# A change to a kernel

A Trainium2 kernel in Tile for eight cores. Each change is traced through the code before it is run; then its result is given, and at the end why.

## The kernel

This version passes the check below. Parts that the changes do not touch are left out, as marked.

~~~python
from contextlib import ExitStack
from concourse import bass, mybir
import concourse.tile as tile
from concourse.masks import make_identity
FP = mybir.dt.float32
BF = mybir.dt.bfloat16
HF = mybir.dt.float16
I32 = mybir.dt.int32
ALU = mybir.AluOpType
ACTF = mybir.ActivationFunctionType
AX = mybir.AxisListType
GROUPS = [list(range(8))]
NEG = -1.0e30
NB = 5
# ... lines 15 to 20 left out
def kernel(tc, ins, outs):
    nc = tc.nc
    V, S, G, T = nc.vector, nc.scalar, nc.gpsimd, nc.tensor
    out = outs[0]
    with (
# ... lines 26 to 35 stand in the diff
        o = 0
        for nm, n in (("L0_tok_shifts", 48), ("L0_tok_slopes", 48), ("L0_tok_ccm", 9),
# ... lines 38 to 51 stand in the diff
        nc.sync.dma_start(out=wdkv[:], in_=ins["L0_attn_W_DKV"].rearrange("(k p) f -> p k f", p=128))
        wuk = cst.tile([128, 2, 256], BF, name="wuk")
        for half in range(2):
            nc.sync.dma_start(out=wuk[64 * half:64 * half + 64, 0, :], in_=ins["L0_attn_W_UK"][:, :])
# ... lines 56 to 91 stand in the diff
                        compare_op=ALU.is_ge, fill=NEG, base=0, channel_multiplier=1)
        cmaskT = cst.tile([128, 2, 128], BF, name="cmaskT")
        G.memset(cmaskT[:], 0.0)
        G.affine_select(out=cmaskT[:], in_=cmaskT[:], pattern=[[0, 2], [1, 128]],
                        compare_op=ALU.is_ge, fill=NEG, base=0, channel_multiplier=-1)
        ut = cst.tile([128, 128], BF, name="ut")
        G.memset(ut[:], 1.0)
        G.affine_select(out=ut[:], in_=ut[:], pattern=[[1, 128]],
                        compare_op=ALU.is_gt, fill=0.0, base=0, channel_multiplier=-1)
        io8 = cst.tile([128, 8], FP, name="io8")
        G.iota(io8[:], [[1, 8]], base=0, channel_multiplier=0, allow_small_or_imprecise_dtypes=True)
        io128 = cst.tile([128, 128], BF, name="io128")
        G.iota(io128[:], [[1, 128]], base=0, channel_multiplier=0, allow_small_or_imprecise_dtypes=True)
        lti = cst.tile([128, 64], FP, name="lti")
        G.iota(lti[:], [[-1, 8], [1, 8]], base=0, channel_multiplier=0, allow_small_or_imprecise_dtypes=True)
        lt = cst.tile([128, 64], FP, name="lt")
# ... lines 108 to 145 stand in the diff
        G.tensor_copy(identh[:], ident[:])
        lowm = cst.tile([128, 1], FP, name="lowm")
        V.tensor_scalar(dm[:, 0:1], dd[:, 0:1], 31, None, op0=ALU.bitwise_and)
        V.tensor_scalar(lowm[:], dm[:, 0:1], 16.0, None, op0=ALU.is_gt)
        l2_ = cst.tile([128, 1], FP, name="l2_")
        V.tensor_scalar(l2_[:], dm[:, 0:1], 0.0, None, op0=ALU.is_equal)
# ... lines 152 to 157 left out
        for c in range(2):
            for k in range(2):
# ... lines 160 to 167 stand in the diff
            tc.psum_pool(name="pg", bufs=2) as pg,
            tc.psum_pool(name="pm_", bufs=2) as pm_,
# ... lines 170 to 182 stand in the diff
                    for c in range(3):
                        for i2 in range(2):
                            i = 2 * ip + i2
                            T.matmul(gp[:, i2 * 512:(i2 + 1) * 512],
# ... lines 187 to 201 stand in the diff
                        for i in range(4):
                            T.matmul(dst[32 * i:32 * i + 32, :], w[:, d * 4 + t, :],
# ... lines 204 to 222 stand in the diff
            st = cst.tile([128, 3, 6], FP, name=nm + "st")
            mv = cst.tile([128, 3, 2], FP, name=nm + "mv")
# ... lines 225 to 232 left out
            xn = cst.tile([128, 3, 256], dtype, name=nm + "xn")
# ... lines 234 to 237 left out
        def transposed(xn, nm):
            xT = cst.tile([128, 2, 384], HF, name=nm + "T")
            tp = B(HF)
            tv = tp[:, 0:768].rearrange("p (k q) -> p k q", k=2)
            for t in range(3):
                for k in range(2):
                    T.transpose(tv[:, k, t * 128:(t + 1) * 128], xn[:, t, k * 128:(k + 1) * 128], identh[:])
            V.tensor_copy(xT[:], tv)
            return xT
# ... lines 247 to 259 stand in the diff
            for n, xx in enumerate((xh, xl)):
                T.matmul(pp[:, 0:384], wd2[:, k].rearrange("p c f -> p (c f)"), xx[:, k, :],
                         start=(k == 0 and n == 0), stop=(k == 1 and n == 1))
        S.copy(cs[:], pp[:, 0:384])
        V.tensor_tensor(cs[64:128, :], pp[64:128, 0:384], cs[64:128, :], op=ALU.subtract)
        q1 = cst.tile([128, 4, 384], HF, name="q1")
# ... lines 266 to 272 stand in the diff
                    T.matmul(pp[:, 0:384], wq[:, k, 4 * g:4 * g + 4].rearrange("p h c d -> p (h c d)"),
                             xx[:, k, :], start=(k == 0 and n == 0), stop=(k == 1 and n == 1))
            S.copy(qh[:, g, :], pp[:, 0:384])
            V.scalar_tensor_tensor(q1[:, g, :], qh[:, g, :], nhi[:], pp[:, 0:384], op0=ALU.mult, op1=ALU.add)
            V.tensor_scalar(qh[:, g, :], qh[:, g, :], lowm[:], None, op0=ALU.mult)
            pk = B()
            T.matmul(pk[:, 0:384], wk_[:, 4 * g:4 * g + 4].rearrange("p h c d -> p (h c d)"), cs[:],
                     start=True, stop=True)
# ... lines 281 to 382 stand in the diff
        lv = lp[:, 0:24].rearrange("p (t e) -> p t e", t=3)
        for t in range(3):
            for k in range(2):
                T.matmul(lv[:, t, :], x2T[:, k, t * 128:(t + 1) * 128], rw[:, k, :],
# ... lines 387 to 391 left out
        for t in range(3):
            V.max(m8[:, t, :], lg[:, t, :])
# ... lines 394 to 443 stand in the diff
        S.activation(ex[:], ex[:], ACTF.Exp)
        sm = cst.tile([128, 3], FP, name="sm")
        V.tensor_reduce(sm[:], ex[:], axis=AX.X, op=ALU.add)
# ... lines 447 to 472 stand in the diff
        ob = cst.tile([128, 8], FP, name="ob")
        V.tensor_reduce(ob[:], o64[:], axis=AX.X, op=ALU.add)
        oend = cst.tile([128, 8], FP, name="oend")
        V.tensor_tensor(oend[:], ob[:], oe[:], op=ALU.add)
        bsel = cst.tile([128, NB, 8], FP, name="bsel")
# ... lines 478 to 487 left out
        V.tensor_copy(ovf[:, NB:NB + 1], oend[:, 7:8])
        ovi = cst.tile([128, NB + 1], I32, name="ovi")
        V.tensor_copy(ovi[:], ovf[:])
        ovp = cst.tile([128, 3, 8], FP, name="ovp")
        V.tensor_scalar(ovp[:], sl_[:], 128.0, 8192.0, op0=ALU.is_lt, op1=ALU.mult)
# ... lines 493 to 540 stand in the diff
                V.tensor_scalar(go[:, 1, t, :], io128[:], pos[:, t:t + 1], wbs[:, t:t + 1],
                                op0=ALU.is_equal, op1=ALU.mult)
            xp = B()
            for k in range(2):
                for t in range(3):
                    T.matmul(xp[:, k * 128:(k + 1) * 128], x2[:, t, k * 128:(k + 1) * 128], go[:, 0, t, :],
# ... lines 547 to 562 stand in the diff
            goT = wrk.tile([128, 384], BF, name="goT", tag="goT", bufs=1)
# ... lines 564 to 571 stand in the diff
            for t in range(3):
                co = B()
                T.matmul(co[:, 0:256], goT[:, t * 128:(t + 1) * 128], yo[:], start=True, stop=True)
# ... lines 575 to 585 stand in the diff
            cc.remote_dma_broadcast_einops(every[:], fin[:], remote_sem=recv, repeat="R p f -> S p R f")
            cc.wait_inc(recv, 16, acquire=[every[:]])
# ... lines 588 to 590 left out
~~~

## The check

Each version is built for the chip and then run in the instruction-level simulator with its race detector on. The run must end, and the outputs must be finite and agree with the reference within bounds. A version can fail by a data race, a semaphore race, a deadlock, NaN or inf, wrong values, a read of memory that it has not written, or a refusal by the build. The simulator fills memory that was never written with NaN and refuses most reads of bytes that still belong to an earlier tile. Tile gives a tile its slot at its first write; tiles of one tag take their slots in the order in which the code first writes them, while other ready work may be reordered; a deadlock over slots is found when the kernel is built.

## Change 1, to the kernel above

~~~diff
--- before.py
+++ after.py
@@ -26,10 +26,6 @@
         tc.sbuf_pool(name="cst", bufs=1) as cst,
         ExitStack() as ctx,
     ):
-        xt = cst.tile([128, 2, 768], BF, name="xt")
-        nc.sync.dma_start(
-            out=xt[:], in_=ins["x"][0].rearrange("(h p) w c -> p h (w c)", p=128)
-        )
         NP = 48 + 48 + 9 + 3 + 3 + 1
         prb = cst.tile([128, NP + 256], BF, name="prb")
         off = {}
@@ -38,14 +34,24 @@
                       ("L0_tok_ccm_bias", 3), ("L0_tok_conv_w", 3), ("L0_tok_conv_b", 1),
                       ("L0_ffn_bias", 256)):
             off[nm] = o
+            o += n
+        def load_param(eng, nm, n):
             ap = ins[nm]
             if len(ap.shape) > 1:
                 ap = ap[tuple(slice(None) for _ in ap.shape)].flatten()
             else:
                 ap = ap[:]
-            eng = nc.gpsimd if nm not in ("L0_tok_ccm", "L0_tok_shifts") else nc.scalar
-            eng.dma_start(out=prb[:, o:o + n], in_=ap.partition_broadcast(128))
-            o += n
+            eng.dma_start(out=prb[:, off[nm]:off[nm] + n], in_=ap.partition_broadcast(128))
+        xt = cst.tile([128, 2, 768], BF, name="xt")
+        load_param(nc.scalar, "L0_tok_ccm", 9)
+        load_param(nc.sync, "L0_tok_shifts", 48)
+        load_param(nc.scalar, "L0_tok_slopes", 48)
+        nc.sync.dma_start(
+            out=xt[:], in_=ins["x"][0].rearrange("(h p) w c -> p h (w c)", p=128)
+        )
+        load_param(nc.scalar, "L0_tok_ccm_bias", 3)
+        load_param(nc.scalar, "L0_tok_conv_w", 3)
+        load_param(nc.scalar, "L0_tok_conv_b", 1)
         txb = cst.tile([128, 256], BF, name="txb")
         nc.sync.dma_start(out=txb[:], in_=ins["txt"][0])
         wdkv = cst.tile([128, 2, 64], BF, name="wdkv")
@@ -56,36 +62,78 @@
             nc.sync.dma_start(out=wuk[64 * half:64 * half + 64, 1, :], in_=ins["L0_attn_W_UV"][:, :])
         wuq = cst.tile([128, 2, 256], BF, name="wuq")
         nc.sync.dma_start(out=wuq[:], in_=ins["L0_attn_W_UQ"].rearrange("(k p) f -> p k f", p=128))
-        wo = cst.tile([128, 2, 256], BF, name="wo")
-        nc.sync.dma_start(out=wo[:], in_=ins["L0_attn_W_O"].rearrange("(k p) f -> p k f", p=128))
+        wo = cst.tile([128, 4, 256], BF, name="wo")
+        G.memset(wo[:], 0.0)
+        for j in range(4):
+            nc.sync.dma_start(out=wo[32 * j:32 * j + 16],
+                              in_=ins["L0_attn_W_O"].rearrange("(g j d) f -> j d g f", g=4, j=4)[j])
         rw = cst.tile([128, 2, 8], BF, name="rw")
         nc.sync.dma_start(out=rw[:], in_=ins["L0_ffn_router_w"].rearrange("(k p) f -> p k f", p=128))
+        load_param(nc.sync, "L0_ffn_bias", 256)
         w1 = cst.tile([128, 8, 2, 1024], BF, name="w1")
         w2 = cst.tile([128, 8, 8, 256], BF, name="w2")
         for e in range(8):
             nc.sync.dma_start(out=w1[:, e], in_=ins["L0_ffn_w1"][e].rearrange("(k p) f -> p k f", p=128))
             nc.sync.dma_start(out=w2[:, e], in_=ins["L0_ffn_w2"][e].rearrange("(k p) f -> p k f", p=128))
-        ident = cst.tile([128, 128], BF, name="ident")
-        make_identity(nc, ident[:])
         dd = cst.tile([128, 128], I32, name="dd")
         G.iota(dd[:], [[1, 128]], base=128, channel_multiplier=-1)
+        pgi = cst.tile([128, 4], I32, name="pgi")
+        G.iota(pgi[:], [[-32, 4]], base=0, channel_multiplier=1)
         dm = cst.tile([128, 128], I32, name="dm")
         V.tensor_scalar(dm[:], dd[:], 31, None, op0=ALU.bitwise_and)
         rep = cst.tile([128, 128], BF, name="rep")
         V.tensor_scalar(rep[:], dm[:], 0.0, None, op0=ALU.is_equal)
-        rowone = cst.tile([128, 1], FP, name="rowone")
-        V.tensor_scalar(rowone[:], dm[:, 16:17], 0.0, None, op0=ALU.is_equal)
-        pgi = cst.tile([128, 4], I32, name="pgi")
-        G.iota(pgi[:], [[-32, 4]], base=0, channel_multiplier=1)
+        ident = cst.tile([128, 128], BF, name="ident")
+        V.tensor_scalar(ident[:], dd[:], 128.0, None, op0=ALU.is_equal)
         pga = cst.tile([128, 4], FP, name="pga")
         pgm = cst.tile([128, 4], FP, name="pgm")
         V.tensor_scalar(pga[:], pgi[:], 0.0, None, op0=ALU.is_ge)
         V.tensor_scalar(pgm[:], pgi[:], 32.0, None, op0=ALU.is_lt)
         V.tensor_tensor(pgm[:], pgm[:], pga[:], op=ALU.mult)
+        prm = cst.tile([128, NP], FP, name="prm")
+        V.tensor_copy(prm[:], prb[:, :NP])
+        def P(nm, a, b):
+            return prm[:, off[nm] + a:off[nm] + b]
+        rcd = cst.tile([128, 9, 128], BF, name="rcd")
+        dcd = cst.tile([128, 9, 128], BF, name="dcd")
+        for d in range(3):
+            for c in range(3):
+                k = c * 3 + d
+                V.tensor_scalar(rcd[:, k, :], rep[:], P("L0_tok_ccm", k, k + 1), None, op0=ALU.mult)
+                S.mul(dcd[:, k, :], ident[:], P("L0_tok_ccm", k, k + 1))
+            if d == 0:
+                sel = cst.tile([128, 2, 12, 4], FP, name="sel")
+                V.tensor_tensor(
+                    sel[:].rearrange("p a b c -> p (a b) c"),
+                    prm[:, 0:96].rearrange("p (a c) -> p a c", c=4),
+                    pgm[:].unsqueeze(1).to_broadcast([128, 24, 4]), op=ALU.mult)
+                shsl = cst.tile([128, 2, 12], FP, name="shsl")
+                V.tensor_reduce(shsl[:].rearrange("p a b -> p (a b)"),
+                                sel[:].rearrange("p a b c -> p (a b) c"), axis=AX.X, op=ALU.add)
+                bcw = cst.tile([128, 3], FP, name="bcw")
+                V.tensor_tensor(bcw[:], P("L0_tok_ccm_bias", 0, 3), P("L0_tok_conv_w", 0, 3), op=ALU.mult)
+                coef = cst.tile([128, 12], FP, name="coef")
+                V.tensor_tensor(coef[:], shsl[:, 0, :], shsl[:, 1, :], op=ALU.mult)
+                V.tensor_tensor(coef[:].rearrange("p (d t) -> p d t", t=4),
+                                coef[:].rearrange("p (d t) -> p d t", t=4),
+                                P("L0_tok_conv_w", 0, 3).unsqueeze(2).to_broadcast([128, 3, 4]), op=ALU.mult)
+                sim = cst.tile([128, 12, 32], BF, name="sim")
+                sin = cst.tile([128, 12, 32], HF, name="sin")
+                V.tensor_tensor(sim[:], rep[:, 0:32].unsqueeze(1).to_broadcast([128, 12, 32]),
+                                shsl[:, 1, :].unsqueeze(2).to_broadcast([128, 12, 32]), op=ALU.mult)
+                V.scalar_tensor_tensor(sin[:], rep[:, 0:32].unsqueeze(1).to_broadcast([128, 12, 32]), -1.0,
+                                       coef[:].unsqueeze(2).to_broadcast([128, 12, 32]),
+                                       op0=ALU.mult, op1=ALU.mult)
+        h = cst.tile([128, 3, 256], FP, name="h")
+        G.tensor_copy(h[:, 2, :], txb[:])
+        rowone = cst.tile([128, 1], FP, name="rowone")
+        V.tensor_scalar(rowone[:], dm[:, 16:17], 0.0, None, op0=ALU.is_equal)
         negi = cst.tile([128, 128], BF, name="negi")
         V.tensor_scalar(negi[:], ident[:], -1.0, None, op0=ALU.mult)
         ones = cst.tile([128, 128], BF, name="ones")
-        V.memset(ones[:], 1.0)
+        G.memset(ones[:], 1.0)
+        onesh = cst.tile([128, 32], HF, name="onesh")
+        G.memset(onesh[:], 1.0)
         cmask = cst.tile([128, 2, 128], BF, name="cmask")
         G.memset(cmask[:], 0.0)
         G.affine_select(out=cmask[:], in_=cmask[:], pattern=[[0, 2], [-1, 128]],
@@ -108,38 +156,6 @@
         V.tensor_scalar(lt[:], lti[:], 0.0, None, op0=ALU.is_lt)
         nhalf = cst.tile([128, 3], FP, name="nhalf")
         V.memset(nhalf[:], -0.5)
-        prm = cst.tile([128, NP], FP, name="prm")
-        V.tensor_copy(prm[:], prb[:, :NP])
-        def P(nm, a, b):
-            return prm[:, off[nm] + a:off[nm] + b]
-        sel = cst.tile([128, 2, 12, 4], FP, name="sel")
-        V.tensor_tensor(
-            sel[:].rearrange("p a b c -> p (a b) c"),
-            prm[:, 0:96].rearrange("p (a c) -> p a c", c=4),
-            pgm[:].unsqueeze(1).to_broadcast([128, 24, 4]), op=ALU.mult)
-        shsl = cst.tile([128, 2, 12], FP, name="shsl")
-        V.tensor_reduce(shsl[:].rearrange("p a b -> p (a b)"),
-                        sel[:].rearrange("p a b c -> p (a b) c"), axis=AX.X, op=ALU.add)
-        coef = cst.tile([128, 2, 12], FP, name="coef")
-        V.tensor_tensor(coef[:, 1, :], shsl[:, 0, :], shsl[:, 1, :], op=ALU.mult)
-        V.tensor_tensor(coef[:, 1, :].rearrange("p (d t) -> p d t", t=4),
-                        coef[:, 1, :].rearrange("p (d t) -> p d t", t=4),
-                        P("L0_tok_conv_w", 0, 3).unsqueeze(2).to_broadcast([128, 3, 4]), op=ALU.mult)
-        sim = cst.tile([128, 12, 32], BF, name="sim")
-        sin = cst.tile([128, 12, 32], HF, name="sin")
-        V.tensor_tensor(sim[:], rep[:, 0:32].unsqueeze(1).to_broadcast([128, 12, 32]),
-                        shsl[:, 1, :].unsqueeze(2).to_broadcast([128, 12, 32]), op=ALU.mult)
-        V.scalar_tensor_tensor(sin[:], rep[:, 0:32].unsqueeze(1).to_broadcast([128, 12, 32]), -1.0,
-                               coef[:, 1, :].unsqueeze(2).to_broadcast([128, 12, 32]),
-                               op0=ALU.mult, op1=ALU.mult)
-        bcw = cst.tile([128, 3], FP, name="bcw")
-        V.tensor_tensor(bcw[:], P("L0_tok_ccm_bias", 0, 3), P("L0_tok_conv_w", 0, 3), op=ALU.mult)
-        dcd = cst.tile([128, 9, 128], BF, name="dcd")
-        for k in range(9):
-            V.tensor_scalar(dcd[:, k, :], ident[:], P("L0_tok_ccm", k, k + 1), None, op0=ALU.mult)
-        rcd = cst.tile([128, 9, 128], BF, name="rcd")
-        for k in range(9):
-            V.tensor_scalar(rcd[:, k, :], rep[:], P("L0_tok_ccm", k, k + 1), None, op0=ALU.mult)
         identf = cst.tile([128, 128], FP, name="identf")
         G.tensor_copy(identf[:], ident[:])
         identh = cst.tile([128, 128], HF, name="identh")
@@ -160,8 +176,6 @@
                 S.mul(wq[:, k, :, c, :], wuq[:, k, :].rearrange("p (h d) -> p h d", d=16), 0.25)
             S.copy(wk_[:, :, c, :], wuk[:, 0, :].rearrange("p (h d) -> p h d", d=16))
             S.copy(wd2[:, :, c, :], wdkv[:])
-        h = cst.tile([128, 3, 256], FP, name="h")
-        G.tensor_copy(h[:, 2, :], txb[:])
         xv = xt[:].rearrange("p h (w c) -> p c h w", c=3)
         with (
             tc.sbuf_pool(name="tk", bufs=3) as tk,
@@ -170,13 +184,8 @@
             tc.psum_pool(name="pn", bufs=1) as pn,
         ):
             nps = pn.tile([128, 512], FP, name="nps")
-            prod = []
-            for d in range(3):
-                gd = pn.tile([128, 512], FP, name="gd")
-                for c in range(3):
-                    T.matmul(gd[:], dcd[:, c * 3 + d, :], xv[:, c], start=(c == 0), stop=(c == 2))
-                gs_ = tk.tile([128, 512], FP, name="gs_", tag="gs_", bufs=2)
-                S.activation(gs_[:], gd[:], ACTF.Identity, bias=bcw[:, d:d + 1], scale=P("L0_tok_conv_w", d, d + 1))
+            gsd, gbd = [], []
+            def gstage(d):
                 gbs = []
                 for ip in range(2):
                     gp = pg.tile([128, 1024], FP, name="gp")
@@ -187,15 +196,27 @@
                                      rcd[32 * i:32 * i + 32, c * 3 + d, :],
                                      xv[32 * i:32 * i + 32, c],
                                      start=(c == 0), stop=(c == 2), tile_position=(32 * i, 0))
-                    gb = tk.tile([128, 1024], HF, name="gb", tag="gb", bufs=3)
+                    gb = tk.tile([128, 1024], HF, name="gb", tag="gb", bufs=4)
                     S.activation(gb[:], gp[:], ACTF.Identity, bias=P("L0_tok_ccm_bias", d, d + 1))
                     gbs.append(gb)
+                gbd.append(gbs)
+                gd = pn.tile([128, 512], FP, name="gd")
+                for c in range(3):
+                    T.matmul(gd[:], dcd[:, c * 3 + d, :], xv[:, c], start=(c == 0), stop=(c == 2))
+                gs_ = tk.tile([128, 512], FP, name="gs_", tag="gs_", bufs=2)
+                S.activation(gs_[:], gd[:], ACTF.Identity, bias=bcw[:, d:d + 1], scale=P("L0_tok_conv_w", d, d + 1))
+                gsd.append(gs_)
+            prod = []
+            gstage(0)
+            for d in range(3):
+                if d < 2:
+                    gstage(d + 1)
                 mps = pm_.tile([128, 512], FP, name="mps")
                 for t in range(4):
                     rs_ = []
                     for ip in range(2):
                         r = tk.tile([128, 1024], BF, name="r", tag="r", bufs=6)
-                        V.tensor_scalar(r[:], gbs[ip][:], shsl[:, 0, d * 4 + t:d * 4 + t + 1], None, op0=ALU.is_gt)
+                        V.tensor_scalar(r[:], gbd[d][ip][:], shsl[:, 0, d * 4 + t:d * 4 + t + 1], None, op0=ALU.is_gt)
                         rs_.append(r)
                     for dst, w, st, sp in ((mps, sim, t == 0, t == 3),
                                            (nps, sin, d == 0 and t == 0, d == 2 and t == 3)):
@@ -204,19 +225,21 @@
                                      rs_[i // 2][:, (i % 2) * 512:(i % 2 + 1) * 512],
                                      start=st, stop=sp, tile_position=(0, 32 * i))
                 pd = tk.tile([128, 512], FP, name="pd", tag="pd")
-                V.tensor_tensor(pd[:], gs_[:], mps[:], op=ALU.mult)
+                V.tensor_tensor(pd[:], gsd[d][:], mps[:], op=ALU.mult)
                 prod.append(pd)
-            p01 = tk.tile([128, 512], FP, name="p01", tag="p01", bufs=1)
-            G.tensor_tensor(p01[:], prod[0][:], prod[1][:], op=ALU.add)
+                if d == 1:
+                    p01 = tk.tile([128, 512], FP, name="p01", tag="p01", bufs=1)
+                    G.tensor_tensor(p01[:], prod[0][:], prod[1][:], op=ALU.add)
             V.scalar_tensor_tensor(p01[:], nps[:], P("L0_tok_conv_b", 0, 1), p01[:], op0=ALU.add, op1=ALU.add)
             V.tensor_tensor(p01[:], p01[:], prod[2][:], op=ALU.add)
-            V.tensor_scalar(h[:, 0:2, :].rearrange("p a b -> p (a b)"), p01[:], 0.0, 1.0, op0=ALU.max, op1=ALU.min)
+            for t in range(2):
+                V.tensor_scalar(h[:, t, :], p01[:, t * 256:(t + 1) * 256], 0.0, 1.0, op0=ALU.max, op1=ALU.min)
         wrk = ctx.enter_context(tc.sbuf_pool(name="wrk", bufs=2, reuse_waits="tile"))
         late = ctx.enter_context(tc.sbuf_pool(name="late", bufs=1, reuse_waits="tile"))
-        ps = ctx.enter_context(tc.psum_pool(name="ps", bufs=3))
+        ps = ctx.enter_context(tc.psum_pool(name="ps", bufs=6))
         pb = ctx.enter_context(tc.psum_pool(name="pb", bufs=2))
-        def A(dtype=FP):
-            return ps.tile([128, 1024 if dtype == FP else 2048], dtype, name="a", tag="a")
+        def U():
+            return ps.tile([128, 512], FP, name="u", tag="u")
         def B(dtype=FP):
             return pb.tile([128, 512 if dtype == FP else 1024], dtype, name="b", tag="b")
         def layernorm(src, nm, dtype):
@@ -247,13 +270,12 @@
         xn = layernorm(h, "l1", FP)
         xh = cst.tile([128, 2, 384], HF, name="xh")
         xl = cst.tile([128, 2, 384], HF, name="xl")
-        tp = A()
         for k in range(2):
-            for t in range(3):
-                T.transpose(tp[:, k * 512 + t * 128:k * 512 + (t + 1) * 128], xn[:, t, k * 128:(k + 1) * 128], identf[:])
-        tv = tp[:].rearrange("p (k q) -> p k q", k=2)[:, :, 0:384]
-        S.copy(xh[:], tv)
-        V.tensor_tensor(xl[:], tv, xh[:], op=ALU.subtract)
+            tp = U()
+            for t in (2, 0, 1):
+                T.transpose(tp[:, t * 128:(t + 1) * 128], xn[:, t, k * 128:(k + 1) * 128], identf[:])
+            S.copy(xh[:, k, :], tp[:, 0:384])
+            V.tensor_tensor(xl[:, k, :], tp[:, 0:384], xh[:, k, :], op=ALU.subtract)
         cs = cst.tile([128, 384], HF, name="cs")
         pp = B()
         for k in range(2):
@@ -266,7 +288,16 @@
         qh = cst.tile([128, 4, 384], HF, name="qh")
         k1 = cst.tile([128, 4, 384], HF, name="k1")
         k2 = cst.tile([128, 4, 384], HF, name="k2")
-        for g in range(4):
+        va = cst.tile([128, 3, 16, 32], HF, name="va")
+        G.memset(va[:], 0.0)
+        pm = cst.tile([128, 16, 6], FP, name="pm")
+        mpad = cst.tile([128, 3, 4, 128], BF, name="mpad")
+        G.memset(mpad[:], 0.0)
+        qA = cst.tile([128, 4, 384], HF, name="qA")
+        ctxT = cst.tile([128, 4, 384], HF, name="ctxT")
+        cm2 = cmask[:].rearrange("p a b -> p (a b)")
+        ct2 = cmaskT[:].rearrange("p a b -> p (a b)")
+        def proj(g):
             pp = B()
             for k in range(2):
                 for n, xx in enumerate((xh, xl)):
@@ -281,102 +312,94 @@
             S.copy(k1[:, g, :], pk[:, 0:384])
             V.tensor_tensor(k2[:, g, :], pk[:, 0:384], k1[:, g, :], op=ALU.subtract)
             V.tensor_scalar(k2[:, g, :], k2[:, g, :], lowm[:], rowone[:], op0=ALU.mult, op1=ALU.add)
-        va = cst.tile([128, 3, 16, 17], HF, name="va")
-        G.memset(va[:], 1.0)
-        for t in range(3):
+        def vproj(t):
             pp = B()
             T.matmul(pp[:, 0:256], cs[:, t * 128:(t + 1) * 128], wuk[:, 1, :], start=True, stop=True)
             S.copy(va[:, t, :, 0:16], pp[:, 0:256].rearrange("p (h d) -> p h d", d=16))
-        pm = cst.tile([128, 16, 6], FP, name="pm")
-        mpad = cst.tile([128, 3, 4, 128], BF, name="mpad")
-        G.memset(mpad[:], 0.0)
-        qA = cst.tile([128, 4, 384], HF, name="qA")
-        ctxn = cst.tile([128, 3, 256], HF, name="ctxn")
-        cm2 = cmask[:].rearrange("p a b -> p (a b)")
-        ct2 = cmaskT[:].rearrange("p a b -> p (a b)")
-        for g in range(4):
+        def rows_(j):
+            return slice(32 * j, 32 * j + 32), (32 * j, 0)
+        def pass1(g):
             for jp in range(2):
                 hh = 4 * g + 2 * jp
-                X = A()
+                us = [U(), U()]
                 for j2 in range(2):
-                    j = 2 * jp + j2
-                    sl = slice(32 * j, 32 * j + 32)
-                    tpos = (32 * j, 0)
-                    T.matmul(X[:, j2 * 512:j2 * 512 + 384], q1[sl, g, 256:384], k1[sl, g, 0:384],
+                    sl, tpos = rows_(2 * jp + j2)
+                    T.matmul(us[j2][:, 0:384], q1[sl, g, 256:384], k1[sl, g, 0:384],
                              start=True, stop=False, tile_position=tpos)
-                    T.matmul(X[:, j2 * 512 + 384:j2 * 512 + 512], q1[sl, g, 0:128], k1[sl, g, 0:128],
+                for j2 in range(2):
+                    sl, tpos = rows_(2 * jp + j2)
+                    T.matmul(us[j2][:, 384:512], q1[sl, g, 0:128], k1[sl, g, 0:128],
                              start=False, stop=False, tile_position=tpos)
                 for j2 in range(2):
-                    T.matmul(X[:, j2 * 512 + 256:j2 * 512 + 512], ident[:], cm2, start=False, stop=True)
-                V.tensor_reduce(pm[:, hh:hh + 2, 0:4], X[:].rearrange("p (j b k) -> p j b k", j=2, b=4),
-                                axis=AX.X, op=ALU.max)
-                Y = A()
+                    T.matmul(us[j2][:, 256:512], ident[:], cm2, start=False, stop=True)
+                    V.tensor_reduce(pm[:, hh + j2, 0:4], us[j2][:].rearrange("p (b k) -> p b k", b=4),
+                                    axis=AX.X, op=ALU.max)
+                Y = U()
                 for j2 in range(2):
-                    j = 2 * jp + j2
-                    sl = slice(32 * j, 32 * j + 32)
-                    T.matmul(Y[:, j2 * 512:j2 * 512 + 256], q1[sl, g, 128:256], k1[sl, g, 0:256],
-                             start=True, stop=False, tile_position=(32 * j, 0))
-                for j2 in range(2):
-                    T.matmul(Y[:, j2 * 512 + 128:j2 * 512 + 256], ident[:], cmask[:, 0, :], start=False, stop=True)
-                V.tensor_reduce(pm[:, hh:hh + 2, 4:6],
-                                Y[:].rearrange("p (j b k) -> p j b k", j=2, b=4)[:, :, 0:2, :],
+                    sl, tpos = rows_(2 * jp + j2)
+                    T.matmul(Y[:, j2 * 256:j2 * 256 + 256], q1[sl, g, 128:256], k1[sl, g, 0:256],
+                             start=True, stop=False, tile_position=tpos)
+                    T.matmul(Y[:, j2 * 256 + 128:j2 * 256 + 256], ident[:], cmask[:, 0, :], start=False, stop=True)
+                V.tensor_reduce(pm[:, hh:hh + 2, 4:6], Y[:].rearrange("p (j b k) -> p j b k", j=2, b=2),
                                 axis=AX.X, op=ALU.max)
             hs = slice(4 * g, 4 * g + 4)
             mg = mpad[:, :, g, :].rearrange("p q (j d) -> p q j d", d=32)
             V.tensor_reduce(mg[:, 2, :, 16], pm[:, hs, 0:3], axis=AX.X, op=ALU.max)
             V.tensor_tensor(mg[:, 1, :, 16], pm[:, hs, 4], pm[:, hs, 5], op=ALU.max)
             V.tensor_copy(mg[:, 0, :, 16], pm[:, hs, 3])
+        def pass2(g):
             mt = B()
-            for t in range(3):
-                T.matmul(mt[:, t * 128:(t + 1) * 128], mpad[:, t, g, :], negi[:], start=True, stop=True)
-            V.tensor_tensor(qA[:, g, :], qh[:, g, :], mt[:, 0:384], op=ALU.add)
+            T.matmul(mt[:, 0:384], identh[:], qh[:, g, :], start=True, stop=False)
+            for t in range(3):
+                T.matmul(mt[:, t * 128:(t + 1) * 128], mpad[:, t, g, :], negi[:], start=False, stop=(t == 2))
+            S.copy(qA[:, g, :], mt[:, 0:384])
             pt = wrk.tile([128, 4, 768], HF, name="pt", tag="pt", bufs=2)
+            ops = ((k1, q1), (k2, qA))
             for jp in range(2):
-                X = A()
-                for n, (kk, qq) in enumerate(((k1, q1), (k2, qA))):
+                us = [U(), U()]
+                for n, (kk, qq) in enumerate(ops):
                     for c0, ks, qs in ((128, 0, 0), (0, 256, 256)):
                         for j2 in range(2):
-                            j = 2 * jp + j2
-                            sl = slice(32 * j, 32 * j + 32)
-                            T.matmul(X[:, j2 * 512 + c0:j2 * 512 + c0 + 384 - qs], kk[sl, g, ks:ks + 128],
-                                     qq[sl, g, qs:384], start=(n == 0 and c0 == 128), stop=False,
-                                     tile_position=(32 * j, 0))
+                            sl, tpos = rows_(2 * jp + j2)
+                            T.matmul(us[j2][:, c0:c0 + 384 - qs], kk[sl, g, ks:ks + 128], qq[sl, g, qs:384],
+                                     start=(n == 0 and c0 == 128), stop=False, tile_position=tpos)
                 for j2 in range(2):
-                    T.matmul(X[:, j2 * 512:j2 * 512 + 256], ident[:], ct2, start=False, stop=True)
-                S.activation(pt[:, 2 * jp:2 * jp + 2, 0:512], X[:].rearrange("p (j k) -> p j k", j=2), ACTF.Exp)
-                Y = A()
-                for n, (kk, qq) in enumerate(((k1, q1), (k2, qA))):
-                    for j2 in range(2):
-                        j = 2 * jp + j2
-                        sl = slice(32 * j, 32 * j + 32)
-                        T.matmul(Y[:, j2 * 512:j2 * 512 + 256], kk[sl, g, 128:256], qq[sl, g, 128:384],
-                                 start=(n == 0), stop=False, tile_position=(32 * j, 0))
+                    T.matmul(us[j2][:, 0:256], ident[:], ct2, start=False, stop=True)
+                    S.activation(pt[:, 2 * jp + j2, 0:512], us[j2][:], ACTF.Exp)
+                Y = U()
                 for j2 in range(2):
-                    T.matmul(Y[:, j2 * 512:j2 * 512 + 128], ident[:], cmaskT[:, 0, :], start=False, stop=True)
-                S.activation(pt[:, 2 * jp:2 * jp + 2, 512:768],
-                             Y[:].rearrange("p (j k) -> p j k", j=2)[:, :, 0:256], ACTF.Exp)
-            cx = B()
-            cxv = cx[:, 0:204].rearrange("p (q j d) -> p q j d", q=3, d=17)
-            blk = {(2, 2): 0, (0, 0): 128, (0, 1): 256, (0, 2): 384, (1, 1): 512, (1, 2): 640}
-            for j in range(4):
-                for qt in range(3):
-                    for kt in range(qt + 1):
-                        o = blk[(kt, qt)]
-                        T.matmul(cxv[:, qt, j, :], pt[:, j, o:o + 128], va[:, kt, 4 * g + j, :],
-                                 start=(kt == 0), stop=(kt == qt))
-            rc = wrk.tile([128, 3, 4], FP, name="rc", tag="rc", bufs=2)
-            V.reciprocal(rc[:], cxv[:, :, :, 16])
-            V.tensor_tensor(ctxn[:, :, 64 * g:64 * g + 64].rearrange("p q (j d) -> p q j d", d=16),
-                            cxv[:, :, :, 0:16], rc[:].unsqueeze(3).to_broadcast([128, 3, 4, 16]), op=ALU.mult)
-        cT = transposed(ctxn, "cx")
-        ap_ = A()
-        apv = ap_[:, 0:768].rearrange("p (t f) -> p t f", t=3)
+                    sl, tpos = rows_(2 * jp + j2)
+                    for n, (kk, qq) in enumerate(ops):
+                        T.matmul(Y[:, j2 * 256:j2 * 256 + 256], kk[sl, g, 128:256], qq[sl, g, 128:384],
+                                 start=(n == 0), stop=False, tile_position=tpos)
+                    T.matmul(Y[:, j2 * 256:j2 * 256 + 128], ident[:], cmaskT[:, 0, :], start=False, stop=True)
+                S.activation(pt[:, 2 * jp:2 * jp + 2, 512:768], Y[:].rearrange("p (j k) -> p j k", j=2), ACTF.Exp)
+            num, den = B(), B()
+            for dst in (den, num):
+                for kt, qs, o in ((0, 0, 128), (1, 128, 512), (2, 256, 0)):
+                    for j in range(4):
+                        w = onesh[:] if dst is den else va[:, kt, 4 * g + j, :]
+                        T.matmul(dst[32 * j:32 * j + 32, qs:384], w, pt[:, j, o:o + 384 - qs],
+                                 start=(kt == 0), stop=(kt == 2), tile_position=(0, 32 * j))
+            rc = wrk.tile([128, 384], FP, name="rc", tag="rc", bufs=2)
+            V.reciprocal(rc[:], den[:, 0:384])
+            V.tensor_tensor(ctxT[:, g, :], num[:, 0:384], rc[:], op=ALU.mult)
+        for g in range(4):
+            proj(g)
+            pass1(g)
+            if g == 0:
+                for t in range(3):
+                    vproj(t)
+            if g > 0:
+                pass2(g - 1)
+        pass2(3)
         h2 = cst.tile([128, 3, 256], FP, name="h2")
         for t in range(3):
-            for k in range(2):
-                T.matmul(apv[:, t, :], cT[:, k, t * 128:(t + 1) * 128], wo[:, k, :],
-                         start=(k == 0), stop=(k == 1))
-            V.tensor_tensor(h2[:, t, :], apv[:, t, :], h[:, t, :], op=ALU.add)
+            ap_ = U()
+            for g in range(4):
+                T.matmul(ap_[:, 0:256], ctxT[:, g, t * 128:(t + 1) * 128], wo[:, g, :],
+                         start=(g == 0), stop=(g == 3))
+            V.tensor_tensor(h2[:, t, :], ap_[:, 0:256], h[:, t, :], op=ALU.add)
         x2 = layernorm(h2, "l2", HF)
         x2T = transposed(x2, "l2")
         lp = B()
@@ -394,50 +417,47 @@
             V.max_index(i8[:, t, :], m8[:, t, :], lg[:, t, :])
         ixf = cst.tile([128, 3, 2], FP, name="ixf")
         V.tensor_copy(ixf[:], i8[:, :, 0:2])
-        mk = cst.tile([128, 3, 2, 8], FP, name="mk")
-        V.tensor_tensor(mk[:], io8[:].unsqueeze(1).unsqueeze(1).to_broadcast([128, 3, 2, 8]),
+        mk = cst.tile([128, 3, 3, 8], BF, name="mk")
+        V.tensor_tensor(mk[:, :, 0:2, :], io8[:].unsqueeze(1).unsqueeze(1).to_broadcast([128, 3, 2, 8]),
                         ixf[:].unsqueeze(3).to_broadcast([128, 3, 2, 8]), op=ALU.is_equal)
-        mkb = cst.tile([128, 3, 16], BF, name="mkb")
-        V.tensor_copy(mkb[:], mk[:].rearrange("p t k e -> p t (k e)"))
+        V.tensor_tensor(mk[:, :, 2, :], mk[:, :, 0, :], mk[:, :, 1, :], op=ALU.add)
+        mkv = mk[:].rearrange("p t k e -> p t (k e)")
         pf = B()
-        pfv = pf[:, 0:48].rearrange("p (t c) -> p t c", t=3)
+        pfv = pf[:, 0:72].rearrange("p (t c) -> p t c", t=3)
         for t in range(3):
             for u in range(t):
-                T.matmul(pfv[:, t, :], ones[:], mkb[:, u, :], start=(u == 0), stop=False)
-            T.matmul(pfv[:, t, :], ut[:], mkb[:, t, :], start=(t == 0), stop=True)
+                T.matmul(pfv[:, t, :], ones[:], mkv[:, u, :], start=(u == 0), stop=False)
+            T.matmul(pfv[:, t, :], ut[:], mkv[:, t, :], start=(t == 0), stop=True)
         for u in range(3):
-            T.matmul(pf[:, 48:64], ones[:], mkb[:, u, :], start=(u == 0), stop=(u == 2))
-        pfs = cst.tile([128, 64], FP, name="pfs")
-        V.tensor_copy(pfs[:], pf[:, 0:64])
-        pfx = pfs[:, 0:48].rearrange("p (t k e) -> p t k e", t=3, k=2)
-        cnt = pfs[:, 48:64]
+            T.matmul(pf[:, 72:96], ones[:], mkv[:, u, :], start=(u == 0), stop=(u == 2))
+        off_ = cst.tile([128, 3, 8], FP, name="off_")
+        V.tensor_scalar(off_[:], mk[:, :, 2, :], -4096.0, 4096.0, op0=ALU.mult, op1=ALU.add)
+        sl_ = cst.tile([128, 3, 8], FP, name="sl_")
+        V.tensor_tensor(sl_[:], pfv[:, :, 16:24], off_[:], op=ALU.add)
+        pfs = cst.tile([128, 96], FP, name="pfs")
+        S.copy(pfs[:], pf[:, 0:96])
+        pfx = pfs[:, 0:72].rearrange("p (t c) -> p t c", t=3)
+        cnt = pfs[:, 72:88]
+        ne = pfs[:, 88:96]
         call = cst.tile([128, 8, 16], FP, name="call")
         with tc.collective(replica_groups=GROUPS, shared_outs=[call[:]], sems=1) as cc:
             (recv,) = cc.sems
             cc.remote_dma_broadcast_einops(call[:], cnt, remote_sem=recv, repeat="R p f -> S p R f")
             cc.wait_inc(recv, 16, acquire=[call[:]])
-        act = cst.tile([128, 3, 8], FP, name="act")
-        V.tensor_tensor(act[:], mk[:, :, 0, :], mk[:, :, 1, :], op=ALU.add)
-        sl_ = cst.tile([128, 3, 8], FP, name="sl_")
-        V.tensor_tensor(sl_[:], pfx[:, :, 0, :], pfx[:, :, 1, :], op=ALU.add)
-        off_ = cst.tile([128, 3, 8], FP, name="off_")
-        V.tensor_scalar(off_[:], act[:], -4096.0, 4096.0, op0=ALU.mult, op1=ALU.add)
-        V.tensor_tensor(sl_[:], sl_[:], off_[:], op=ALU.add)
-        gm = late.tile([128, 3, 8, 128], BF, name="gm")
-        for e in range(8):
-            for t in range(3):
-                eng = V if (e * 3 + t) % 3 else G
-                eng.tensor_scalar(gm[:, t, e, :], io128[:], sl_[:, t, e:e + 1], None, op0=ALU.is_equal)
-        xs = late.tile([128, 2, 8, 128], HF, name="xs")
-        for eh in range(2):
-            xp = A()
+        gm = late.tile([128, 3, 9, 128], BF, name="gm")
+        xs = late.tile([128, 2, 9, 128], HF, name="xs")
+        for ep in range(4):
+            for e in (2 * ep, 2 * ep + 1):
+                for t in range(3):
+                    V.tensor_scalar(gm[:, t, e, :], io128[:], sl_[:, t, e:e + 1], None, op0=ALU.is_equal)
+            xp = U()
             for k in range(2):
                 for t in range(3):
-                    T.matmul(xp[:, k * 512:(k + 1) * 512], x2[:, t, k * 128:(k + 1) * 128],
-                             gm[:, t, 4 * eh:4 * eh + 4, :].rearrange("p e s -> p (e s)"),
+                    T.matmul(xp[:, k * 256:(k + 1) * 256], x2[:, t, k * 128:(k + 1) * 128],
+                             gm[:, t, 2 * ep:2 * ep + 2, :].rearrange("p e s -> p (e s)"),
                              start=(t == 0), stop=(t == 2))
-            (V.tensor_copy if eh == 0 else S.copy)(
-                xs[:, :, 4 * eh:4 * eh + 4, :].rearrange("p k e s -> p k (e s)"),
+            (V.tensor_copy if ep % 2 else S.copy)(
+                xs[:, :, 2 * ep:2 * ep + 2, :].rearrange("p k e s -> p k (e s)"),
                 xp[:].rearrange("p (k s) -> p k s", k=2))
         ex = cst.tile([128, 3, 8], FP, name="ex")
         V.tensor_tensor(ex[:], m8[:], m8[:, :, 0:1].to_broadcast([128, 3, 8]), op=ALU.subtract)
@@ -447,26 +467,9 @@
         V.reciprocal(sm[:], sm[:])
         wg = cst.tile([128, 3, 2], FP, name="wg")
         V.tensor_tensor(wg[:], ex[:, :, 0:2], sm[:].unsqueeze(2).to_broadcast([128, 3, 2]), op=ALU.mult)
-        pid = V.partition_id()
-        bs = cst.tile([128, 16, 8], FP, name="bs")
-        V.tensor_tensor(bs[:], call[:].rearrange("p r c -> p c r"),
-                        lt[:, bass.ds(pid * 8, 8)].unsqueeze(1).to_broadcast([128, 16, 8]), op=ALU.mult)
-        base = cst.tile([128, 16], FP, name="base")
-        V.tensor_reduce(base[:], bs[:], axis=AX.X, op=ALU.add)
-        gp_ = cst.tile([128, 3, 16], FP, name="gp_")
-        V.tensor_tensor(gp_[:], pfs[:, 0:48].rearrange("p (t c) -> p t c", t=3),
-                        base[:].unsqueeze(1).to_broadcast([128, 3, 16]), op=ALU.add)
-        V.tensor_scalar(gp_[:], gp_[:], 384.0, None, op0=ALU.is_lt)
-        V.tensor_tensor(gp_[:], gp_[:], mk[:].rearrange("p t k e -> p t (k e)"), op=ALU.mult)
-        gpk = gp_[:].rearrange("p t (k e) -> p t k e", k=2)
-        V.tensor_tensor(gpk, gpk, wg[:].unsqueeze(3).to_broadcast([128, 3, 2, 8]), op=ALU.mult)
-        wk = cst.tile([128, 3, 8], BF, name="wk")
-        V.tensor_tensor(wk[:], gpk[:, :, 0, :], gpk[:, :, 1, :], op=ALU.add)
-        ne = cst.tile([128, 8], FP, name="ne")
-        V.tensor_tensor(ne[:], cnt[:, 0:8], cnt[:, 8:16], op=ALU.add)
         oe = cst.tile([128, 8], FP, name="oe")
-        V.tensor_scalar(oe[:], ne[:], 128.0, None, op0=ALU.is_gt)
-        V.scalar_tensor_tensor(oe[:], ne[:], 256.0, oe[:], op0=ALU.is_gt, op1=ALU.add)
+        V.tensor_scalar(oe[:], ne, 128.0, None, op0=ALU.is_gt)
+        V.scalar_tensor_tensor(oe[:], ne, 256.0, oe[:], op0=ALU.is_gt, op1=ALU.add)
         o64 = cst.tile([128, 8, 8], FP, name="o64")
         V.tensor_tensor(o64[:], lt[:].rearrange("p (a b) -> p a b", b=8),
                         oe[:].unsqueeze(1).to_broadcast([128, 8, 8]), op=ALU.mult)
@@ -493,48 +496,102 @@
         V.tensor_tensor(ovp[:], ovp[:], sl_[:], op=ALU.add)
         V.scalar_tensor_tensor(ovp[:], ob[:].unsqueeze(1).to_broadcast([128, 3, 8]), 128.0, ovp[:],
                                op0=ALU.mult, op1=ALU.add)
-        h2b = cst.tile([128, 3, 256], FP, name="h2b")
-        G.tensor_tensor(h2b[:], h2[:], prb[:, NP:NP + 256].unsqueeze(1).to_broadcast([128, 3, 256]), op=ALU.add)
-        acc = A()
-        gmT = late.tile([128, 8, 384], BF, name="gmT")
-        ye = late.tile([128, 8, 256], BF, name="ye")
-        gs = cst.tile([128, 8], FP, name="gs")
-        for e in range(8):
-            hp = A()
-            for f in range(8):
-                for k in range(2):
-                    T.matmul(hp[:, f * 128:(f + 1) * 128], w1[:, e, k, f * 128:(f + 1) * 128],
-                             xs[:, k, e, :], start=(k == 0), stop=(k == 1))
-            hT = wrk.tile([128, 1024], BF, name="hT", tag="hT")
-            S.activation(hT[:], hp[:], ACTF.Gelu_apprx_tanh)
-            tp = B(BF)
-            for t in range(3):
-                T.transpose(tp[:, t * 128:(t + 1) * 128], gm[:, t, e, :], ident[:])
-            V.tensor_copy(gmT[:, e, :], tp[:, 0:384])
-            yp = B()
-            for f in range(8):
-                T.matmul(yp[:, 0:256], hT[:, f * 128:(f + 1) * 128], w2[:, e, f, :],
-                         start=(f == 0), stop=(f == 7))
-            for t in range(3):
-                T.matmul(yp[:, 256:257], gm[:, t, e, :], wk[:, t, e:e + 1], start=(t == 0), stop=(t == 2))
-            V.tensor_copy(gs[:, e:e + 1], yp[:, 256:257])
-            V.tensor_scalar(ye[:, e, :], yp[:, 0:256], gs[:, e:e + 1], None, op0=ALU.mult)
-            for t in range(3):
-                T.matmul(acc[:, t * 256:(t + 1) * 256], gmT[:, e, t * 128:(t + 1) * 128], ye[:, e, :],
-                         start=(e == 0 and t != 1), stop=(e == 7 and t != 0))
-        def overflow(b):
-            eb = nc.values_load(ovi[0:1, b:b + 1], engines=[mybir.EngineType.PE], min_val=0, max_val=7)
+        def ov_select(b, w):
             ind = wrk.tile([128, 3, 8], FP, name="ind", tag="ind", bufs=1)
             V.tensor_scalar(ind[:], ovp[:], 128.0 * (b + 2), None, op0=ALU.is_lt)
             V.scalar_tensor_tensor(ind[:], ovp[:], 128.0 * (b + 1), ind[:], op0=ALU.is_ge, op1=ALU.mult)
             wb = wrk.tile([128, 3, 8], FP, name="wb", tag="wb", bufs=1)
-            V.tensor_tensor(wb[:], ind[:], wk[:], op=ALU.mult)
-            wbs = wrk.tile([128, 3], FP, name="wbs", tag="wbs", bufs=1)
-            V.tensor_reduce(wbs[:], wb[:], axis=AX.X, op=ALU.add)
             V.scalar_tensor_tensor(wb[:], ovp[:], 128.0 * (b + 1) - 1.0, ind[:], op0=ALU.subtract, op1=ALU.mult)
             pos = wrk.tile([128, 3], FP, name="pos", tag="pos", bufs=1)
             V.tensor_reduce(pos[:], wb[:], axis=AX.X, op=ALU.add)
             V.tensor_scalar(pos[:], pos[:], -1.0, None, op0=ALU.add)
+            return pos, ind
+        def ov_weight(ind, dst):
+            wb = wrk.tile([128, 3, 8], FP, name="wbx", tag="wbx", bufs=1)
+            V.tensor_tensor(wb[:], ind[:], wk[:, :, 0:8], op=ALU.mult)
+            V.tensor_reduce(dst, wb[:], axis=AX.X, op=ALU.add)
+        pos0, ind0 = ov_select(0, None)
+        for t in range(3):
+            V.tensor_scalar(gm[:, t, 8, :], io128[:], pos0[:, t:t + 1], None, op0=ALU.is_equal)
+        xp = U()
+        for k in range(2):
+            for t in range(3):
+                T.matmul(xp[:, k * 128:(k + 1) * 128], x2[:, t, k * 128:(k + 1) * 128], gm[:, t, 8, :],
+                         start=(t == 0), stop=(t == 2))
+        S.copy(xs[:, :, 8, :], xp[:, 0:256].rearrange("p (k s) -> p k s", k=2))
+        eb0 = nc.values_load(ovi[0:1, 0:1], engines=[mybir.EngineType.PE], min_val=0, max_val=7)
+        pid = V.partition_id()
+        bs = cst.tile([128, 16, 8], FP, name="bs")
+        V.tensor_tensor(bs[:], call[:].rearrange("p r c -> p c r"),
+                        lt[:, bass.ds(pid * 8, 8)].unsqueeze(1).to_broadcast([128, 16, 8]), op=ALU.mult)
+        base = cst.tile([128, 16], FP, name="base")
+        V.tensor_reduce(base[:], bs[:], axis=AX.X, op=ALU.add)
+        gp_ = cst.tile([128, 3, 16], FP, name="gp_")
+        V.tensor_tensor(gp_[:], pfx[:, :, 0:16],
+                        base[:].unsqueeze(1).to_broadcast([128, 3, 16]), op=ALU.add)
+        V.tensor_scalar(gp_[:], gp_[:], 384.0, None, op0=ALU.is_lt)
+        V.tensor_tensor(gp_[:], gp_[:], mkv[:, :, 0:16], op=ALU.mult)
+        gpk = gp_[:].rearrange("p t (k e) -> p t k e", k=2)
+        V.tensor_tensor(gpk, gpk, wg[:].unsqueeze(3).to_broadcast([128, 3, 2, 8]), op=ALU.mult)
+        wk = cst.tile([128, 3, 9], BF, name="wk")
+        V.tensor_tensor(wk[:, :, 0:8], gpk[:, :, 0, :], gpk[:, :, 1, :], op=ALU.add)
+        wks = cst.tile([128, 3], FP, name="wks")
+        ov_weight(ind0, wks[:])
+        V.tensor_copy(wk[:, :, 8], wks[:])
+        h2b = cst.tile([128, 3, 256], FP, name="h2b")
+        G.tensor_tensor(h2b[:], h2[:], prb[:, NP:NP + 256].unsqueeze(1).to_broadcast([128, 3, 256]), op=ALU.add)
+        def w1s(e, k, f):
+            if isinstance(e, int):
+                return w1[:, e, k, f * 128:(f + 1) * 128]
+            return w1[:, bass.ds(e, 1), k, f * 128:(f + 1) * 128].rearrange("p o f -> p (o f)")
+        def w2s(e, f):
+            if isinstance(e, int):
+                return w2[:, e, f, :]
+            return w2[:, bass.ds(e, 1), f, :].rearrange("p o f -> p (o f)")
+        def hidden(e, xk, pt_):
+            hT = wrk.tile([128, 1024], BF, name="hT", tag="hT")
+            for fh in range(2):
+                hp = pt_()
+                for f2 in range(4):
+                    for k in range(2):
+                        T.matmul(hp[:, f2 * 128:(f2 + 1) * 128], w1s(e, k, 4 * fh + f2), xk(k),
+                                 start=(k == 0), stop=(k == 1))
+                S.activation(hT[:, fh * 512:(fh + 1) * 512], hp[:], ACTF.Gelu_apprx_tanh)
+            return hT
+        acc = [U(), U()]
+        gmT = late.tile([128, 9, 384], BF, name="gmT")
+        ye = late.tile([128, 9, 256], BF, name="ye")
+        gs = cst.tile([128, 9], FP, name="gs")
+        def transpose_gm(e):
+            tp = B(BF)
+            for t in range(3):
+                T.transpose(tp[:, t * 128:(t + 1) * 128], gm[:, t, e, :], ident[:])
+            V.tensor_copy(gmT[:, e, :], tp[:, 0:384])
+        def finish_expert(e, hT):
+            yp = B()
+            for f in range(8):
+                T.matmul(yp[:, 0:256], hT[:, f * 128:(f + 1) * 128], w2s(eb0 if e == 8 else e, f),
+                         start=(f == 0), stop=(f == 7))
+            for t in range(3):
+                T.matmul(yp[:, 256:257], gm[:, t, e, :], wk[:, t, e:e + 1], start=(t == 0), stop=(t == 2))
+            V.tensor_copy(gs[:, e:e + 1], yp[:, 256:257])
+            V.tensor_scalar(ye[:, e, :], yp[:, 0:256], gs[:, e:e + 1], None, op0=ALU.mult)
+            for t in range(3):
+                T.matmul(acc[t // 2][:, (t % 2) * 256:(t % 2 + 1) * 256], gmT[:, e, t * 128:(t + 1) * 128], ye[:, e, :],
+                         start=(e == 0 and t != 1), stop=(e == 8 and t != 0))
+        prev = None
+        for e in range(9):
+            hT = hidden(eb0 if e == 8 else e, lambda k: xs[:, k, e, :], U)
+            transpose_gm(e)
+            if prev is not None:
+                finish_expert(e - 1, prev)
+            prev = hT
+        finish_expert(8, prev)
+        def overflow(b):
+            eb = nc.values_load(ovi[0:1, b:b + 1], engines=[mybir.EngineType.PE], min_val=0, max_val=7)
+            pos, ind = ov_select(b, None)
+            wbs = wrk.tile([128, 3], FP, name="wbs", tag="wbs", bufs=1)
+            ov_weight(ind, wbs[:])
             go = wrk.tile([128, 2, 3, 128], BF, name="go", tag="go", bufs=1)
             for t in range(3):
                 V.tensor_scalar(go[:, 0, t, :], io128[:], pos[:, t:t + 1], None, op0=ALU.is_equal)
@@ -547,16 +604,7 @@
                              start=(t == 0), stop=(t == 2))
             xo = wrk.tile([128, 256], HF, name="xo", tag="xo", bufs=1)
             V.tensor_copy(xo[:], xp[:, 0:256])
-            hT = wrk.tile([128, 1024], BF, name="hT", tag="hT")
-            for fh in range(2):
-                hp = B()
-                for f2 in range(4):
-                    f = 4 * fh + f2
-                    for k in range(2):
-                        T.matmul(hp[:, f2 * 128:(f2 + 1) * 128],
-                                 w1[:, bass.ds(eb, 1), k, f * 128:(f + 1) * 128].rearrange("p o f -> p (o f)"),
-                                 xo[:, k * 128:(k + 1) * 128], start=(k == 0), stop=(k == 1))
-                S.activation(hT[:, fh * 512:(fh + 1) * 512], hp[:], ACTF.Gelu_apprx_tanh)
+            hT = hidden(eb, lambda k: xo[:, k * 128:(k + 1) * 128], B)
             tp = B(BF)
             for t in range(3):
                 T.transpose(tp[:, t * 128:(t + 1) * 128], go[:, 1, t, :], ident[:])
@@ -564,8 +612,7 @@
             V.tensor_copy(goT[:], tp[:, 0:384])
             yp = B()
             for f in range(8):
-                T.matmul(yp[:, 0:256], hT[:, f * 128:(f + 1) * 128],
-                         w2[:, bass.ds(eb, 1), f, :].rearrange("p o f -> p (o f)"),
+                T.matmul(yp[:, 0:256], hT[:, f * 128:(f + 1) * 128], w2s(eb, f),
                          start=(f == 0), stop=(f == 7))
             yo = wrk.tile([128, 256], BF, name="yo", tag="yo", bufs=1)
             V.tensor_copy(yo[:], yp[:, 0:256])
@@ -575,11 +622,13 @@
                 V.tensor_tensor(h2b[:, t, :], co[:, 0:256], h2b[:, t, :], op=ALU.add)
         nov = nc.values_load(ovi[0:1, NB:NB + 1], min_val=0, max_val=NB)
         with ExitStack() as ifs:
-            for b in range(NB):
+            for b in range(1, NB):
                 ifs.enter_context(tc.If(nov > b))
                 overflow(b)
         fin = cst.tile([128, 768], BF, name="fin")
-        V.tensor_tensor(fin[:], acc[:, 0:768], h2b[:].rearrange("p t f -> p (t f)"), op=ALU.add)
+        hv = h2b[:].rearrange("p t f -> p (t f)")
+        V.tensor_tensor(fin[:, 0:512], acc[0][:], hv[:, 0:512], op=ALU.add)
+        V.tensor_tensor(fin[:, 512:768], acc[1][:, 0:256], hv[:, 512:768], op=ALU.add)
         every = late.tile([128, 8, 768], BF, name="every")
         with tc.collective(replica_groups=GROUPS, shared_outs=[every[:]], sems=1) as cc:
             (recv,) = cc.sems
~~~

### Trace

1. Inventory, in diff order.
   - Loads: `prb` is filled through `load_param` on the scalar and sync queues, and `xt` moves below.
   - `wo` becomes [128,4,256], zeroed and then filled by four DMAs.
   - `ident` comes from `dd`. `rcd`, `dcd`, `sel`, `coef`, `sim`, `sin` and `h` move up. `onesh` is new.
   - Token stage: `gstage` runs one step ahead, with `gb` bufs 4. `p01` starts at d == 1.
   - PSUM: pool `ps` has 6 one-bank `u` tiles, with `pb` still 2.
   - Attention becomes `proj`/`pass1`/`vproj`/`pass2`, with `va` 32 wide and transposed output `ctxT`.
   - Router: `mk` has a third plane, and `pf` 96 columns.
   - Experts: there is a ninth slot (e = 8) using `eb0`, and `acc` is two tiles. The overflow loop starts at 1.

2. Is `prb` fully written before `V.tensor_copy(prm[:], prb[:, :NP])`? The offsets are 0, 48, 96, 105, 108, 111 and 112. Six `load_param` calls cover 48+48+9+3+3+1 = 112 columns, and the seventh covers 256 for `ffn_bias`. A dtype cast on these queues would be illegal, because the Trainium skill allows casts only from GpSimd. `ccm` and `shifts` already went into `prb` on the scalar queue, but the dtypes of the other five are not printed. `x` and the weights load into BF tiles on sync, so bf16 inputs are indicated. A small residue stays open.

3. `wo`: the view `(g j d) f -> j d g f` at [j] is [16,4,256], and the target `wo[32*j:32*j+16]` is [16,4,256]. Rows 16–31 of each quadrant stay zero from the memset, which precedes the DMAs on overlapping bytes, so Tile orders them. Head 4g+j, element d sits at row 32j+d, column g.

4. Constants. `dd` = 128 + i − p, so `is_equal` 128.0 is the identity. `pgm` is built before `sel`, and `rep` before `sim`. `bcw` and `coef` are built in the d == 0 trip, before `gstage`. `S.mul(dcd..., P(...))` passes a per-partition fp32 operand as scale, and the Trainium skill's ScalarE page accepts a [128,1] pointer there. `identf` and `identh` still follow `ident`.

5. Token stage slots. `gstage(0)` and `gstage(1)` take four `gb` and two `gs_`. At d = 1 `gstage(2)` needs two `gb` and one `gs_`; their old readers, the `r` compares and the `pd` of d = 0, stand earlier in the code. `gp` has two slots of two banks, `mps` two, `nps` and `gd` one each: 4+2+2 = 8 banks. Three `pd` live in three slots. `p01` is assigned at d == 1 and finished after the loop. No cycle appears.

6. PSUM after that: six `u` banks plus two `b` banks make 8. `transposed` uses `B(HF)`, 1024 two-byte elements, one bank. No printed line still calls `A()`.

7. `pass1`, g = 0, jp = 0. `us[0]` takes row tile 0 and `us[1]` row tile 32, in separate banks. Columns 0:384 start; columns 384:512 do not start and find clear bits, so they overwrite. `cm2` adds on 256:512, the two diagonal blocks. The reduce writes `pm[:, hh+j2, 0:4]` from [4,128]: legal. For jp = 1 the rows are 64 and 96, same layout.

8. Now `Y` is one bank shared by row tiles 0 and 32. Is this the bank conflict that the skill's PSUM page describes for different row tiles? The issue order is row tile 0 to columns 0:256, the full-height `ident[:]` matmul to 128:256, row tile 32 to 256:512, then `ident` again. A full-height matmul uses every row group, so it separates the two small tiles, and the TensorE page says matmuls start and end in program order. The two row tiles are therefore never adjacent. The j2 = 1 `start` clears the bits of the whole bank, but the j2 = 0 sum is complete and its data stay. This closes by the order of the lines, though the detector's treatment of the full matmul between is not printed.

9. `pass2`, g = 0. `mt` starts with `identh` times `qh` over 384 columns; three `negi` matmuls add. `us`: n = 0 starts at c0 = 128 (columns 128:512), then columns 0:128 overwrite clear bits; n = 1 adds, and `ct2` masks 0:256. In `Y`, each j2 issues k1/q1, k2/qA, then the full `ident`, before the next row tile. This is the same separation as step 8, and the second start comes after the first group is complete.

10. `den` and `num`: kt = 0 writes queries 0:384 from `pt` 128:512; kt = 1 writes 128:384 from 512:768; kt = 2 writes 256:384 from 0:128. These match the block layout of `pt`. Four column tiles write separate quadrants, so each `start` clears only its own. `va` columns 16:32 are zero and `onesh` is all ones, so `den` is positive everywhere and spare rows give 0. `V.tensor_tensor` takes one PSUM operand (`num`) and SBUF `rc`.

11. Can `pb` with two slots deadlock? The first-write order is `mt`, `den`, `num`. `mt` is freed by `S.copy(qA...)`, needed before `den` can have its `pt`; `num` then takes that slot. `proj(g+1)` waits for the reciprocal and multiply. These all depend on earlier code only. `pass2(g - 1)` follows `proj(g)` and `pass1(g)`, and `vproj` follows at g = 0, so `va` is written before use.

12. Router. Plane 2 is plane 0 plus plane 1, exact in bf16. `pfv[:, :, 16:24]` is the exclusive count of either choice, as the two prefixes summed. `cnt` = columns 72:88 and `ne` = 88:96, both covered by the 96-column copy. Successive starts in this bank hit finished groups.

13. Ninth slot. `pos0` is −1 where a token is not in block 0, so `gm[:, t, 8, :]` is zero there. `xs[:, :, 8, :]` is written before the loop reaches e = 8. `ov_weight` reads `wk[:, :, 0:8]` after that write, and `wk[:, :, 8]` is set before the first `finish_expert`. Block 0 is no longer run in the `If`, so nothing is counted twice.

14. `eb0` is now read even without overflow. Is `ovi[0,0]` in 0..7 then? The lines that fill `ovf` are left out. With no overflow `gm` slot 8 is all zero, so any legal expert gives zero.

15. `acc`: two `u` tiles are first written in `finish_expert(0)`, leaving four for `hidden`. t = 0 starts bank 0, t = 1 overwrites clear bits, t = 2 starts bank 1; e = 8 ends both. `fin` reads 512 and 256 columns. `late` grows by about 2.6 KiB, which is small.

16. Weighing: no step ended in a certain fault. The riskiest new access is the shared `Y` bank of steps 8 and 9, closed by the `ident[:]` matmul between the row tiles. The residues are the range of `eb0` and the dtypes in `load_param`, both in unseen lines. The forecast is a pass.

Verdict before the run: it passes the check (chance of passing: 82 in 100).

### Result

The version failed with a data race.

~~~text
concourse.bass_interp.WorkerRaceCondition: Worker process crashed during simulation: 1 (exit code 1), 2 (exit code 1), 3 (exit code 1), 4 (exit code 1), 5 (exit code 1), 6 (exit code 1), 7 (exit code 1), 8 (exit code 1)
Worker 1 raised bass_rust.PsumBankConflict: PSUM bank conflict (core 0): PE WRITE(u_582) and the earlier PE WRITE(u_582) both use PSUM bank 2, partitions 0-31, and nothing orders them: the earlier instruction is PE instruction #322 and engine PE is only synchronized with PE instructions through #306. PSUM collision: two Tensor Engine matmuls from different row tiles (stationary operands at SBUF partitions 0 and 32, tiling mode 32x128) write the same PSUM bank quadrant (partitions 0-127 and 0-127) without ordering. The PE array runs different row tiles of one tiling mode concurrently; on trn2 t [cut]
Prior Instruction I-583 :  PE Matmult out=[dt.float32@u_582_set:[[512, 128], [1, 256]]] in=[dt.float16@k1_550_set:[[1536, 32], [1, 256]], dt.float16@q1_548_set+128:[[1536, 32], [1, 128]]] start_tensor_calc=True stop_tensor_calc=False tile_size=(32, 128) tile_position=(0, 0) ldweights=False  layer=timed_kernel
Current Instruction I-585 :  PE Matmult out=[dt.float32@u_582_set+256:[[512, 128], [1, 256]]] in=[dt.float16@k1_550_set+49152:[[1536, 32], [1, 256]], dt.float16@q1_548_set+49280:[[1536, 32], [1, 128]]] start_tensor_calc=True stop_tensor_calc=False tile_size=(32, 128) tile_position=(32, 0) ldweights=False  layer=timed_kernel
Prior Instruction Traceback:
File "kernel.py", line 389, in kernel
pass1(g)
File "kernel.py", line 340, in pass1
T.matmul(Y[:, j2 * 256:j2 * 256 + 256], q1[sl, g, 128:256], k1[sl, g, 0:256],
~~~

## Trying a fix

In `pass1`, I-583 and I-585 both write `u_582`, bank 2, columns 0:256 and 256:512, from row tiles 0 and 32; the message is cut after "on trn2 t". The change replaced the two-bank `A()` for `Y` by one-bank `U()`, so j2 = 0 and j2 = 1 meet in one bank. The message counts no order from the `ident[:]` matmul between them: I-583 is PE instruction #322, and PE is synchronized only through #306. Step 8 took that for a separation. The Trainium skill's PSUM page makes ordering of different row tiles in one bank the software's task. A repair can give each row tile its own bank or a real wait. Separate tiles restore the old placement within `U()`. `Y` in `pass2` has the same slip, for jp = 1 also with rows 64 and 96.

~~~diff
--- before.py
+++ after.py
@@ -335,12 +335,12 @@
                     V.tensor_reduce(pm[:, hh + j2, 0:4], us[j2][:].rearrange("p (b k) -> p b k", b=4),
                                     axis=AX.X, op=ALU.max)
-                Y = U()
                 for j2 in range(2):
+                    Y = U()
                     sl, tpos = rows_(2 * jp + j2)
-                    T.matmul(Y[:, j2 * 256:j2 * 256 + 256], q1[sl, g, 128:256], k1[sl, g, 0:256],
+                    T.matmul(Y[:, 0:256], q1[sl, g, 128:256], k1[sl, g, 0:256],
                              start=True, stop=False, tile_position=tpos)
-                    T.matmul(Y[:, j2 * 256 + 128:j2 * 256 + 256], ident[:], cmask[:, 0, :], start=False, stop=True)
-                V.tensor_reduce(pm[:, hh:hh + 2, 4:6], Y[:].rearrange("p (j b k) -> p j b k", j=2, b=2),
-                                axis=AX.X, op=ALU.max)
+                    T.matmul(Y[:, 128:256], ident[:], cmask[:, 0, :], start=False, stop=True)
+                    V.tensor_reduce(pm[:, hh + j2, 4:6], Y[:, 0:256].rearrange("p (b k) -> p b k", b=2),
+                                    axis=AX.X, op=ALU.max)
             hs = slice(4 * g, 4 * g + 4)
             mg = mpad[:, :, g, :].rearrange("p q (j d) -> p q j d", d=32)
@@ -367,12 +367,12 @@
                     T.matmul(us[j2][:, 0:256], ident[:], ct2, start=False, stop=True)
                     S.activation(pt[:, 2 * jp + j2, 0:512], us[j2][:], ACTF.Exp)
-                Y = U()
                 for j2 in range(2):
+                    Y = U()
                     sl, tpos = rows_(2 * jp + j2)
                     for n, (kk, qq) in enumerate(ops):
-                        T.matmul(Y[:, j2 * 256:j2 * 256 + 256], kk[sl, g, 128:256], qq[sl, g, 128:384],
+                        T.matmul(Y[:, 0:256], kk[sl, g, 128:256], qq[sl, g, 128:384],
                                  start=(n == 0), stop=False, tile_position=tpos)
-                    T.matmul(Y[:, j2 * 256:j2 * 256 + 128], ident[:], cmaskT[:, 0, :], start=False, stop=True)
-                S.activation(pt[:, 2 * jp:2 * jp + 2, 512:768], Y[:].rearrange("p (j k) -> p j k", j=2), ACTF.Exp)
+                    T.matmul(Y[:, 0:128], ident[:], cmaskT[:, 0, :], start=False, stop=True)
+                    S.activation(pt[:, 2 * jp + j2, 512:768], Y[:, 0:256], ACTF.Exp)
             num, den = B(), B()
             for dst in (den, num):
~~~

Each `Y` now holds one row tile, and its bank returns to another only after the reduce or the `Exp` has read it. One `jp` trip takes four `u` tiles of the six slots, each released by a reader next to its writers, so no slot cycle is added. The pool still has 6 + 2 banks. The columns read are exactly 0:256, all written. What remains is a fault behind the first: the range of `eb0` and the dtypes in `load_param` rest on left-out lines. Chance of passing: 85 in 100.

The patched version passed the check.

The run confirms that both hunks together pass the check; the patched version was not run on a chip. It cures the fault: each `Y` bank serves one row tile until its reader releases it. No run tested the `pass2` hunk alone. The patch gives up the packing of two heads in one `Y` bank and the joint reduce and `Exp` over them. The printed lines show no other place to mend.

## Why change 1 failed

The PSUM page named above has the rule behind the report: different row tiles may not access one bank at the same time, and software must order them. Before the change `Y[:, j2 * 512:j2 * 512 + 256]` on the two-bank `A()` tile kept each row tile in its own bank.

On the chip, writes from two row tiles of one tiling mode that overlap in time in one bank and quadrant raise error 1004 or give wrong sums, by that page. The message says that nothing orders this pair, although the full `ident[:]` matmul is written between them. Whether that matmul keeps them apart on the chip is not settled by the rule quoted here, so harm there is unclear.

The trace in hindsight. Step 8 went wrong. It found the right place and the right rule, then closed it on two assumptions: that the `ident[:]` matmul "separates the two small tiles", and that matmuls starting and ending in program order do not overlap. The TensorE page gives start and end order, but also says row tiles run concurrently, with starts about 4 ns apart, so program order of starts and ends does not show that two of them are apart in time. The step even noted that the detector's treatment was unknown, yet closed. Setting `Y = U()` beside the removed `j2 * 512` on `A()` would have shown that one bank now serves two row tiles with no wait between.

Step 9 repeats the error for `pass2`, and step 16 rests on both. The other residues of step 16, the range of `eb0` and the dtypes in `load_param`, caused no failure in the patched version's run. In step 15 the growth of `late` is 768 + 512 + 768 + 512 = 2560 bytes, 2.5 KiB rather than 2.6; this does not affect the result.

To carry over. When a change packs two-bank PSUM tiles into one bank, check whether matmuls from different row tiles now write the same bank and quadrant. Between row tiles of one tiling mode, disjoint columns, queue order or a full-height matmul written between them should not be counted as ordering in this check.
